# A change to a kernel

A Trainium2 kernel in raw Bass. Each change is traced through the code before it is run; then its result is given, and at the end why.

## The inputs

The reference program's inputs, by name, type and shape:

~~~text
x: float32 [32, 256, 128]
adj: float32 [32, 256, 256]
L0_gnn_w_se: float32 [3, 128]
L0_gnn_b_se: float32 [3]
L0_gnn_conv1_w: float32 [128, 128, 1]
L0_gnn_bn1_g: float32 [128]
L0_gnn_bn1_b: float32 [128]
L0_gnn_bn1_m: float32 [128]
L0_gnn_bn1_v: float32 [128]
L0_gnn_conv2_w: float32 [128, 128, 17]
L0_gnn_bn2_g: float32 [128]
L0_gnn_bn2_b: float32 [128]
L0_gnn_bn2_m: float32 [128]
L0_gnn_bn2_v: float32 [128]
L0_gnn_w_msg: float32 [128, 128]
L0_gnn_b_msg: float32 [128]
L0_gnn_w_ih: float32 [384, 256]
L0_gnn_b_ih: float32 [384]
L0_gnn_w_hh: float32 [384, 128]
L0_gnn_b_hh: float32 [384]
L1_gnn_eps: float32 [1]
L1_gnn_W1: float32 [128, 256]
L1_gnn_b1: float32 [256]
L1_gnn_W2: float32 [256, 128]
L1_gnn_b2: float32 [128]
~~~

## The kernel

This version passes the check below. Parts that the changes do not touch are left out, as marked.

~~~python
import concourse.bass as bass
from concourse import mybir
from contextlib import ExitStack
F32 = mybir.dt.float32
F32R = mybir.dt.float32r
ALU = mybir.AluOpType
ACT = mybir.ActivationFunctionType
BN_EPS = 1e-5
LN_EPS = 1e-5
def build_program(nc, x, adj, w_se, b_se, conv1_w, bn1_g, bn1_b, bn1_m, bn1_v, conv2_w, bn2_g, bn2_b, bn2_m,
                  bn2_v, w_msg, b_msg, w_ih, b_ih, w_hh, b_hh, eps, W1, b1, W2, b2, out):
    B, N, D = x.shape
    HID = W1.shape[1]
    TAPS = conv2_w.shape[2]
    P = 128
    BP = 2
    PAIRS = B // BP
    QUADS = PAIRS // 2
    M = N // 2
    T = BP * N
    TILES = T // P
    PAD = TAPS // 2
    J = N // 4
    JP = J + 5
    HP = 4 * JP
# ... lines 26 to 28 left out
    HALF = 4 * J
    AHEAD = 3
    RING, NAT_RING, T_RING = 4, 3, 5
    SQ = 32
# ... lines 33 to 52 left out
    GATE_R, GATE_Z, GATE_N = range(3)
# ... lines 54 to 57 left out
    BN1, BN2, BIH, BHH, B1 = 0, 4, 8, 11, 14
    VECS = 16
# ... lines 60 to 62 left out
    with ExitStack() as ctx:
        def sb(name, shape, dt=F32):
            return ctx.enter_context(nc.sbuf_tensor(name, shape, dt))
        def sem(name):
            return ctx.enter_context(nc.semaphore(name))
        ps = ctx.enter_context(nc.psum_tensor("ps", [P, 8, 512], F32))
        CV, A1, DA, DB, GR, GNH, GNI, GZ = range(8)
        ident = sb("ident", [P, P])
        conv1_nat = sb("conv1_nat", [P, D])
        late = sb("late", [P, D * TAPS])
# ... lines 73 to 79 left out
        cols = sb("cols", [P, VECS])
# ... lines 81 to 88 left out
        gin2 = sb("gin2", [P, 2, D])
# ... lines 90 to 96 left out
        b_rs = sb("b_rs", [P, 1])
        b_zs = sb("b_zs", [P, 1])
# ... lines 99 to 102 left out
        b2_row = sb("b2_row", [P, D])
        diag = sb("diag", [P, P])
        minus_half = sb("minus_half", [P, 2 * TILES])
        ln_eps = sb("ln_eps", [P, 2 * TILES])
# ... lines 107 to 109 left out
        xT = [sb(f"xT{k}", [P, T]) for k in range(T_RING)]
# ... lines 111 to 114 left out
        last_y2 = g1[:, 0:T].rearrange("c (t f) -> c t f", f=D)
# ... lines 116 to 132 left out
        hidden = sb("hidden", [P, 2, T])
# ... lines 134 to 141 left out
        r_t = sb("r_t", [P, T])
        z_t = sb("z_t", [P, T])
        ghn = sb("ghn", [P, T])
        u = sb("u", [P, T])
        n_t = sb("n_t", [P, T])
        d = sb("d", [P, T])
        yT = sb("yT", [P, T])
        st = sb("st", [P, 2 * TILES, 6])
        mean = sb("mean", [P, 2 * TILES])
        half = sb("half", [P, 2 * TILES])
        sq = sb("sq", [P, 2 * TILES])
        var = sb("var", [P, 2 * TILES])
# ... lines 154 to 159 stand in the diff
        h_hi = sb("h_hi", [P, T], F32R)
        h_lo = sb("h_lo", [P, T], F32R)
        h_plain = v_t[:].rearrange("c v j -> c (v j)")[:, 0:T]
        ident_zero = sem("ident_zero")
        ident_ready = sem("ident_ready")
# ... lines 165 to 200 left out
        out_free = [sem(f"out_free{k}") for k in range(2)]
# ... lines 202 to 211 left out
        r_done = sem("r_done")
        z_done = sem("z_done")
        n_done = sem("n_done")
        y_turned = sem("y_turned")
        agg_done = sem("agg_done")
        hidden0_done = sem("hidden0_done")
        hidden1_done = sem("hidden1_done")
        gin_done = sem("gin_done")
# ... lines 220 to 225 left out
        exp_ready = sem("exp_ready")
# ... lines 227 to 230 left out
        ghn_ready = sem("ghn_ready")
        r_tanh = sem("r_tanh")
        z_tanh = sem("z_tanh")
        n_ready = sem("n_ready")
        x1_ready = sem("x1_ready")
        h_hi_ready = sem("h_hi_ready")
        h_copied = sem("h_copied")
        hidden_ready = sem("hidden_ready")
        out_ready = sem("out_ready")
# ... lines 240 to 253 left out
        u_done = sem("u_done")
        w_ready = sem("w_ready")
        e_ready = sem("e_ready")
        y_ready = sem("y_ready")
        last_d_ready = sem("last_d_ready")
        ln_stats = sem("ln_stats")
        ln_sums = sem("ln_sums")
        ln_terms = sem("ln_terms")
# ... lines 262 to 267 stand in the diff
        lr_built = sem("lr_built")
        d_ready = sem("d_ready")
# ... lines 270 to 275 stand in the diff
        def tile_range(piece):
            return range(2 * piece[0], 2 * (piece[0] + piece[1]))
        def columns_of(piece):
            return slice(N * piece[0], N * (piece[0] + piece[1]))
        def y_bank(n, piece):
            if piece == WHOLE:
                return A1 if n == PAIRS - 1 else GR
            return (GR, CV)[piece[0]]
        def agg_bank(n, piece):
            if piece == WHOLE:
                return GNH if n == PAIRS - 1 else A1
            return (GNI, GZ)[piece[0]]
        def hidden_psum(piece, h):
            if piece == WHOLE:
                return ps[:, DA + h, :]
            return ps[:, ((GNH, GR), (DA, DB))[piece[0]][h], 0:N]
# ... lines 292 to 308 stand in the diff
        assert sum(n for _, _, n in WAVES) == BLOCKS
        def wave_of(block_):
            return 1 + max(n for n, (_, first, _) in enumerate(WAVES) if first <= block_)
        STEPS = 6
        def turn_bank(k):
            return {1: GNH, 2: GR}.get(k, A1)
        POINT_BANK = {minus(0): CV, plus(0): GNI, minus(1): GNH, plus(1): CV, minus(2): GNI, plus(2): CV, INF: GNH}
        def conv1_bank(k):
            if k < AHEAD:
                return GNI if k == 0 else GR
            return CV if k % 2 == 0 else GNI
        def out_tile(i):
            return out_nat[i % 2]
        block = ctx.enter_context(nc.Block())
        @block.sync
        def _(sp):
            def load_x(k):
                if k >= NAT_RING:
                    sp.wait_ge(x_turned, k - NAT_RING + 1)
                sp.dma_start(x_nat[k % NAT_RING][:], x_pairs[k]).then_inc(x_loaded[k % NAT_RING], 16)
            def load_adj(i):
                if i >= 2:
                    sp.wait_ge(adj_turned, i - 1)
                for k in range(P // SQ):
                    for b in range(BP):
                        dst = adj_sq[i % 2][k * SQ:(k + 1) * SQ, b].rearrange("n t (r c) -> n t r c", c=SQ)
                        sp.dma_start(dst, adj_squares[i, k, :, b]).then_inc(adj_loaded[i % 2], 16)
            def store(i):
                sp.wait_ge(out_ready, i + 1)
                sp.dma_start(out_pairs[i], out_tile(i)[:].rearrange("p (b t) d -> p b t d", b=BP))\
                    .then_inc(out_free[i % 2], 16)
            load_x(0)
            sp.dma_start(conv1_nat[:], conv1_w.rearrange("o i k -> o (i k)")).then_inc(conv1_loaded, 16)
            for k, vector in enumerate((bn1_v, bn1_g, bn1_b, bn1_m)):
                sp.dma_start(vecs[BN1 + k:BN1 + k + 1, :], vector.unsqueeze(0)).then_inc(vecs_loaded, 16)
            load_x(1)
            sp.dma_start(msg_nat[:], w_msg).then_inc(msg_loaded, 16)
            sp.dma_start(se_nat[:], w_se).then_inc(msg_loaded, 16)
            load_x(2)
            sp.dma_start(hh_nat[:], w_hh.rearrange("(g o) i -> o g i", g=3)).then_inc(hh_loaded, 16)
            load_adj(0)
            sp.dma_start(ih_nat[:], w_ih.rearrange("(g o) i -> o g i", g=3)).then_inc(ih_loaded, 16)
            sp.dma_start(gin1[:], W1).then_inc(gin_loaded, 16)
            sp.dma_start(gin2[:], W2.rearrange("(h p) d -> p h d", h=2)).then_inc(gin_loaded, 16)
# ... lines 353 to 355 left out
            for i in range(PAIRS):
                if i + AHEAD + NAT_RING < PAIRS:
                    load_x(i + AHEAD + NAT_RING)
                if i + 2 < PAIRS:
                    load_adj(i + 2)
# ... lines 361 to 368 stand in the diff
                sp.wait_ge(out_free[k], 16 * (QUADS + k))
        @block.gpsimd
        def _(pool):
            pool.memset(ident[:], 0.0).then_inc(ident_zero, 1)
# ... lines 373 to 378 left out
            pool.memset(ln_eps[:, LN1_SLOTS], 4 * LN_EPS)
# ... lines 380 to 383 left out
            pool.memset(minus_half[:], -0.5).then_inc(consts_ready, 1)
            for dst, vector in ((bse_row, b_se), (bmsg_row, b_msg), (b2_row, b2), (eps_col, eps)):
                pool.dma_start(dst[:], vector.partition_broadcast(P)).then_inc(rows_loaded, 16)
# ... lines 387 to 392 left out
            pool.tensor_tensor(bn_r[:], bn_t[:], minus_half[:, 0:2], ALU.pow).then_inc(bn_rsqrt, 1)
            pool.wait_ge(bn_ready, 1)
            pool.tensor_tensor(ls[:].rearrange("c p a -> c (p a)"), bn_scale[:, 1:2].to_broadcast([P, 6]),
                               lambdas[:].rearrange("c p a -> c (p a)"), ALU.mult).then_inc(ls_ready, 1)
            def build_lr(k):
                hi, lo = lr[:, :, 0:3], lr[:, :, 6:9]
                if k >= 1:
                    pool.wait_ge(lr_turned, k)
                pool.wait_ge(s_ready, k + 1)
                pool.tensor_tensor(s_sq[:], s_nat[:], s_nat[:], ALU.mult)
                pool.tensor_tensor(lr[:, :, 12:15], s_nat[:], s_nat[:], ALU.mult)
                pool.tensor_copy(hi, s_nat[:]).then_inc(s_hi_ready, 1)
                pool.wait_ge(s_hi_ready, k + 1)
                pool.tensor_tensor(lo, s_nat[:], hi.bitcast(F32), ALU.subtract)
                pool.tensor_tensor(lr[:, :, 15:18], s_sq[:], lr[:, :, 12:15].bitcast(F32),
                                   ALU.subtract).then_inc(s_lo_ready, 1)
                pool.tensor_copy(lr[:, :, 3:6], hi.bitcast(F32))
                for at in (0, 6):
                    pool.tensor_scalar(lr[:, :, S_PAD + at:S_PAD + at + 3], hi.bitcast(F32), -2.0, 0.0,
                                       ALU.mult, ALU.add)
                pool.wait_ge(s_lo_ready, k + 1)
                pool.tensor_tensor(lr[:, :, S_PAD + 18:S_PAD + 24], lr[:, :, 12:18].bitcast(F32),
                                   zeros[:], ALU.add)
                pool.tensor_copy(lr[:, :, 9:12], lo.bitcast(F32))
                for at in (3, 9):
                    ins = pool.tensor_scalar(lr[:, :, S_PAD + at:S_PAD + at + 3], lo.bitcast(F32), -2.0, 0.0,
                                             ALU.mult, ALU.add)
                ins.then_inc(lr_built, 1)
            def scale_shift(n, slots):
                pool.wait_ge(ln_terms, n)
                pool.tensor_tensor(neg_mean[:, slots], mean[:, slots], minus_half[:, slots], ALU.mult)
                pool.wait_ge(ln_var, n)
                pool.tensor_tensor(rstd[:, slots], var[:, slots], minus_half[:, slots], ALU.pow).then_inc(ln_rstd, 1)
# ... lines 426 to 436 stand in the diff
            pool.wait_ge(gin_loaded, 16 * 2)
# ... lines 438 to 461 stand in the diff
            for k, vector in enumerate((bn2_v, bn2_g, bn2_b, bn2_m)):
                act.dma_start(vecs[BN2 + k:BN2 + k + 1, :], vector.unsqueeze(0)).then_inc(vecs_loaded, 16)
            for at, vector in ((BIH, b_ih), (BHH, b_hh), (B1, b1)):
                n = vector.shape[0] // P
                act.dma_start(vecs[at:at + n, :], vector.rearrange("(k c) -> k c", k=n)).then_inc(vecs_loaded, 16)
            def copy_x(k):
                bank = turn_bank(k)
                act.wait_ge(x_turned, k + 1)
                act.activation(x_hi[k % RING][:], ps[:, bank, :], ACT.Copy).then_inc(x_hi_ready, 1)
                act.activation(xT[k % T_RING][:], ps[:, bank, :], ACT.Copy).then_inc(xT_ready, 1)
            def first_conv_out(k):
# ... lines 473 to 476 left out
                src = ps[:, conv1_bank(k), :].rearrange("c (b n) -> c b n", b=BP)
                dst = hs[:, at * HP:(at + BP) * HP].rearrange("c (b n) -> c b n", b=BP)[:, :, PAD:PAD + N]
                act.activation(dst, src, ACT.Relu, bias=bn_shift[:, 0:1], scale=bn_scale[:, 0:1])\
                    .then_inc(h1_ready, 1)
            def shift_x(k):
# ... lines 482 to 484 left out
                act.activation(yc[(k // 2) % 2][:, k % 2, :], xT[k % T_RING][:], ACT.Identity,
                               bias=bn_shift[:, 1:2]).then_inc(xs_ready, 1)
# ... lines 487 to 517 left out
            def conv_first(i):
                act.wait_ge(conv_added, i // 2 + 1)
                if i >= 1:
                    act.wait_ge(z_done, i)
                act.activation(xc_hi[:], yc[(i // 2) % 2][:, i % 2, :], ACT.Relu).then_inc(xc_hi_ready, 1)
            def xn_first(i):
                act.wait_ge(xn_done, i + 1)
                act.activation(xn_hi[:], ps[:, GNI, :], ACT.Copy).then_inc(xn_hi_ready, 1)
            def gate_hidden(i):
                act.wait_ge(xgate_done, i + 1)
                act.activation(ghn[:], ps[:, GNH, :], ACT.Identity, bias=cols[:, BHH + GATE_N:BHH + GATE_N + 1])\
                    .then_inc(ghn_ready, 1)
            def reset_gate(i):
                act.wait_ge(r_done, i + 1)
                act.activation(r_t[:], ps[:, GR, :], ACT.Tanh, bias=b_rs[:], scale=0.5).then_inc(r_tanh, 1)
            def update_gate(i):
# ... lines 534 to 547 stand in the diff
            def agg_first(n):
                act.wait_ge(agg_done, n)
                act.activation(h_hi[:], ps[:, A1, :], ACT.Copy).then_inc(h_hi_ready, 1)
            def agg_copy(n, piece=WHOLE):
# ... lines 552 to 563 stand in the diff
                if i >= 2:
                    act.wait_ge(out_free[i % 2], 16 * (i // 2))
                for t in range(TILES):
                    ins = act.activation(out_tile(i)[:, t, :], y2[:, t, :], ACT.Identity,
                                         bias=shift[:, TILES + t:TILES + t + 1],
                                         scale=rstd[:, TILES + t:TILES + t + 1])
                ins.then_inc(out_ready, 1)
            def copy_wave(n):
                bank, first, blocks = WAVES[n]
# ... lines 573 to 576 left out
            act.activation(conv1_hi[:], ps[:, GZ, 0:P], ACT.Copy).then_inc(conv1_hi_ready, 1)
            copy_x(0)
            act.wait_ge(vecs_turned, 1)
            act.activation(cols[:], ps[:, CV, 0:VECS], ACT.Copy).then_inc(cols_ready, 1)
# ... lines 581 to 587 left out
            act.activation(msgse[:, 0:P + 3], ps[:, GZ, 0:P + 3], ACT.Copy).then_inc(msgse_ready, 1)
# ... lines 589 to 606 left out
            for i in range(PAIRS - 1):
                q, even = i // 2, i % 2 == 0
                ahead = q + 1 if not even and q + 1 < QUADS else None
# ... lines 610 to 660 left out
                reset_gate(i)
                if ahead is not None:
                    v_first(ahead, 2)
                update_gate(i)
                if message(i) is not None:
                    relu_msg(message(i))
            last = PAIRS - 1
            conv_first(last)
            exponential(last)
# ... lines 670 to 694 stand in the diff
                dve.wait_ge(xT_ready, k + 1)
                dve.tensor_tensor(x_lo[k % RING][:], ps[:, turn_bank(k), :], x_hi[k % RING][:].bitcast(F32),
                                  ALU.subtract).then_inc(x_ready, 1)
            def split_wave(n):
                bank, first, blocks = WAVES[n]
                dve.wait_ge(w_hi_ready, n + 1)
                dve.tensor_tensor(w_lo[:, first:first + blocks, :], ps[:, bank, 0:blocks * P],
                                  w_hi[:, first:first + blocks, :].bitcast(F32), ALU.subtract).then_inc(w_split, 1)
            def padded(tile, at, n=2):
                return tile[:, at:at + 4 * VN].rearrange("c (j s) -> c j s", s=4)[:, :, 0:n]
            def v_pair(q, a, step):
# ... lines 706 to 710 left out
                dve.scalar_tensor_tensor(v_t[:, minus(a), :], ev[:, :, 0], -ALPHAS[a], ev[:, :, 1],
                                         ALU.mult, ALU.add).then_inc(v_ready, 1)
            def v_unit_first(q):
# ... lines 714 to 717 left out
                dve.tensor_tensor(ev[:], ev[:], padded(hs, 0), ALU.add).then_inc(v_step, 1)
            def v_differences(q):
                dve.tensor_tensor(g1[:], hs[:, 2:2 + GLEN], hs[:, 0:GLEN], ALU.subtract).then_inc(v_step, 1)
# ... lines 721 to 788 left out
            def turn_adj(i):
                dve.wait_ge(adj_loaded[i % 2], 16 * (P // SQ) * BP * (i // 2 + 1))
                if i < 2:
                    dve.wait_ge(u_ready, 3)
                else:
                    dve.wait_ge(agg_done, i - 1)
                dve.transpose(adjT[i % 2][:].rearrange("c b n -> c (b n)"),
                              adj_sq[i % 2][:].rearrange("c b t n -> c (b t n)")).then_inc(adj_turned, 1)
            def mask(i):
                dve.wait_ge(adj_turned, i + 1)
                dve.wait_ge(exp_ready, i + 1)
                if i >= 1:
                    dve.wait_ge(xn_done, i)
                dve.tensor_tensor(amask[:], adjT[i % 2][:], expd[:], ALU.mult).then_inc(amask_ready, 1)
# ... lines 803 to 813 left out
            def new_gate(i):
                dve.wait_ge(r_tanh, i + 1)
                dve.wait_ge(ghn_ready, i + 1)
                dve.scalar_tensor_tensor(u[:], r_t[:], 1.0, ghn[:], ALU.add, ALU.mult).then_inc(u_done, 1)
                dve.wait_ge(n_done, i + 1)
                dve.wait_ge(u_done, i + 1)
                dve.scalar_tensor_tensor(u[:], u[:], 0.5, ps[:, GNI, :], ALU.mult, ALU.add).then_inc(w_ready, 1)
            def state_out(i):
                dve.wait_ge(z_tanh, i + 1)
                dve.wait_ge(d_ready, i + 1)
                dve.scalar_tensor_tensor(d[:], z_t[:], 1.0, d[:], ALU.add, ALU.mult).then_inc(e_ready, 1)
# ... lines 825 to 834 stand in the diff
                dve.wait_ge(y2_ready, n)
# ... lines 836 to 843 stand in the diff
                dve.tensor_tensor(var[:, slots], st[:, slots, 2], st[:, slots, 5], ALU.add).then_inc(ln_sums, 1)
# ... lines 845 to 851 stand in the diff
                    .then_inc(ln_var, 1)
            def agg_second(n):
                dve.wait_ge(h_hi_ready, n)
                dve.tensor_tensor(h_lo[:], ps[:, A1, :], h_hi[:].bitcast(F32), ALU.subtract).then_inc(h_ready, 1)
            def ln2_residual(n, piece=WHOLE):
                ts = tiles_of(piece)
                dve.wait_ge(gin_done, n)
                dve.wait_ge(x1b_ready, n)
                src = ps[:, out_bank(piece), :].rearrange("c (t f) -> c t f", t=TILES)[:, ts]
                dve.tensor_tensor((y2 if piece == WHOLE else last_y2)[:, ts], src, x1b[:, ts], ALU.add)\
                    .then_inc(y2_ready, 1)
# ... lines 863 to 870 left out
            dve.tensor_tensor(parts_unit[1], taps[:, :, :, 3], taps[:, :, :, 1], ALU.add).then_inc(tap_terms, 1)
# ... lines 872 to 875 left out
            dve.tensor_tensor(u_unit[0], parts_unit[0], parts_unit[1], ALU.subtract).then_inc(u_ready, 1)
# ... lines 877 to 921 left out
            for i in range(PAIRS - 1):
                q, even = i // 2, i % 2 == 0
                ahead = q + 1 if not even and q + 1 < QUADS else None
# ... lines 925 to 966 left out
                else:
# ... lines 968 to 972 left out
                    if ahead is not None:
                        conv_sum(ahead, 0)
                    conv_second(i)
                    if ahead is not None:
                        v_other(ahead, 2)
                new_gate(i)
                if message(i) is not None:
                    message_out(message(i))
                if ahead is not None:
                    v_second(ahead, 2)
                if i >= 1:
# ... lines 984 to 1030 stand in the diff
                pe.matmul(dst, w_hi[:, block_, :], moving_hi, start=start, stop=False)
                pe.matmul(dst, w_hi[:, block_, :], moving_lo, start=False, stop=False)
                return pe.matmul(dst, w_lo[:, block_, :], moving_hi, start=False, stop=stop)
            def gate_product(bank, source, g, moving_hi, moving_lo, start, stop):
                return split_product(ps[:, bank, :], GATE[source] + g, moving_hi[:], moving_lo[:], start, stop)
            def point(q, v):
# ... lines 1037 to 1039 left out
                dst = ps[:, POINT_BANK[v], 0:HALF].rearrange("c (b j) -> c b j", b=4)
# ... lines 1041 to 1044 left out
            def point_minus(q, a):
# ... lines 1046 to 1051 left out
                elif a == 1:
                    if i >= 0:
                        pe.wait_ge(ghn_ready, i + 1)
                    else:
                        pe.wait_ge(rows_ready, 1)
                elif a == 2 and i >= 1:
                    pe.wait_ge(w_ready, i)
                point(q, minus(a)).then_inc(minus_done, 1)
            def point_plus(q, a):
                i = 2 * q + (-1 if a == 0 else 0)
                if q == 0:
                    pe.wait_ge(w_split, wave_of(point_block(plus(a), 3)))
                if a == 0 and i < 0:
                    pe.wait_ge(h1_ready, 1)
                elif a == 0 and i >= 1:
                    pe.wait_ge(w_ready, i)
                elif a == 1:
                    pe.wait_ge(minus_copied, 3 * q + 1)
                    if q >= 1 and 2 * q + 2 < PAIRS:
                        pe.wait_ge(h1_ready, 2 * q + 3)
                elif a == 2:
                    pe.wait_ge(pm_ready, 3 * q + 2)
                point(q, plus(a)).then_inc(plus_done, 1)
# ... lines 1075 to 1080 left out
            def turn_wave(n):
                bank, first, blocks = WAVES[n]
# ... lines 1083 to 1128 left out
            def first_conv(k):
# ... lines 1130 to 1136 left out
                dst, hi, lo = ps[:, conv1_bank(k), :], x_hi[k % RING][:], x_lo[k % RING][:]
# ... lines 1138 to 1202 left out
            def conv_gates(i):
                pe.wait_ge(xc_ready, i + 1)
                for g, bank, done in ((GATE_R, GR, r_done), (GATE_N, GNI, n_done), (GATE_Z, GZ, z_done)):
                    gate_product(bank, FROM_CONV, g, xc_hi, xc_lo, False, True).then_inc(done, 1)
# ... lines 1207 to 1212 left out
            def neighbours(i):
                pe.wait_ge(msg_ready, i + 1)
                pe.wait_ge(amask_ready, i + 1)
                if i % 2 == 0 and head(i) is not None:
# ... lines 1217 to 1219 left out
                batch_products(WHOLE, GNI, msg[i % 2], amask).then_inc(xn_done, 1)
            def turn_y(n, piece=WHOLE):
                bank = y_bank(n, piece)
                pe.wait_ge(y_ready, n)
                for t in tile_range(piece):
# ... lines 1225 to 1231 stand in the diff
                    if head(i + 1) is not None:
                        pe.wait_ge(x_ready, head(i + 1) + 1)
                    elif i >= 1:
                        pe.wait_ge(y2_ready, i)
                batch_products(piece, bank, x1, adjT[i % 2]).then_inc(agg_done, 1)
            def gin_hidden(n, i):
                pe.wait_ge(gin_split, 1)
                pe.wait_ge(h_ready, n)
                pe.wait_ge(exp_ready, i + 1)
                for h, done in ((0, hidden0_done), (1, hidden1_done)):
                    dst, out_cols = hidden_psum(WHOLE, h), slice(h * P, (h + 1) * P)
                    pe.matmul(dst, gin1_hi[:, out_cols], h_hi[:], start=True, stop=False)
                    pe.matmul(dst, gin1_hi[:, out_cols], h_lo[:], start=False, stop=False)
                    pe.matmul(dst, gin1_lo[:, out_cols], h_hi[:], start=False, stop=True).then_inc(done, 1)
            def plain_hidden(n, h, piece=WHOLE):
# ... lines 1247 to 1262 stand in the diff
            pe.wait_ge(conv1_loaded, 16)
            pe.transpose(ps[:, GZ, 0:P], conv1_nat[:], ident[:]).then_inc(conv1_turned, 1)
            turn_x(0)
            pe.wait_ge(vecs_loaded, 16 * 11)
            pe.transpose(ps[:, CV, 0:VECS], vecs[:], ident[0:VECS, 0:VECS]).then_inc(vecs_turned, 1)
# ... lines 1268 to 1276 left out
            pe.transpose(ps[:, GZ, P:P + 3], se_nat[:], ident[0:3, 0:3]).then_inc(msgse_turned, 1)
# ... lines 1278 to 1295 left out
            for i in range(PAIRS - 1):
                q, even = i // 2, i % 2 == 0
                ahead = q + 1 if not even and q + 1 < QUADS else None
                if i >= 1:
                    turn_lr(i)
                if even:
# ... lines 1302 to 1307 stand in the diff
                    pe.wait_ge(h1_ready, 3)
                    turn_wave(6)
                distances(i)
                if head(i) is not None:
                    turn_x(head(i))
                if i == 0:
                    pe.wait_ge(hh_loaded, 16)
                    pe.wait_ge(w_split, 6)
# ... lines 1316 to 1322 stand in the diff
                    first_conv(head(i))
                if i == 0:
                    turn_wave(8)
                    pe.wait_ge(ih_loaded, 16)
                    pe.wait_ge(x_ready, AHEAD + 1)
                    turn_wave(9)
                if even:
                    point_plus(q, 2)
# ... lines 1331 to 1333 left out
                if i == 0:
                    pe.wait_ge(exp_ready, 1)
# ... lines 1336 to 1355 left out
            last = PAIRS - 1
            hi, lo = x_hi[last % RING], x_lo[last % RING]
            distances(last)
            x_gates(last)
            pe.wait_ge(r_tanh, last)
            gate_product(GR, FROM_X, GATE_R, hi, lo, True, False)
            pe.wait_ge(y2_ready, last - 1)
            turn_y(last)
            pe.wait_ge(xc_ready, PAIRS)
            pe.wait_ge(w_ready, last)
            for g, bank in ((GATE_R, GR), (GATE_N, GNI), (GATE_Z, GZ)):
                gate_product(bank, FROM_CONV, g, xc_hi, xc_lo, g == GATE_N, False)
            pe.wait_ge(msg_ready, PAIRS)
# ... lines 1369 to 1386 stand in the diff
                for h in range(2):
                    plain_hidden(PAIRS + k, h, HALVES[k])
            for k in range(BP):
                gin_out(PAIRS + k, HALVES[k])
# ... lines 1391 to 1410 left out
~~~

## The check

Each version is built for the chip and then run in the instruction-level simulator with its race detector on. The run must end, and the outputs must be finite and agree with the reference within bounds. A version can fail by a data race, a semaphore race, a deadlock, NaN or inf, wrong values, a read of memory that it has not written, or a refusal by the build. The simulator fills memory that was never written with NaN and refuses most reads of bytes that still belong to an earlier tile.

## Change 1, to the kernel above

~~~diff
--- before.py
+++ after.py
@@ -154,6 +154,7 @@
         rstd = sb("rstd", [P, 2 * TILES])
         shift = sb("shift", [P, 2 * TILES])
         neg_mean = sb("neg_mean", [P, 2 * TILES])
+        moments = sb("moments", [P, TILES, 2])
         x1 = sb("x1", [P, TILES, D])
         mix_x1 = x1[:].rearrange("c t f -> c (t f)")
         mix = (yT[:, 0:2 * P], u[:, 0:2 * P], mix_x1[:, 0:2 * P], mix_x1[:, 2 * P:4 * P])
@@ -262,6 +263,11 @@
         ln_var = sem("ln_var")
         h_ready = sem("h_ready")
         y2_ready = sem("y2_ready")
+        tail_stats = sem("tail_stats")
+        tail_moments = sem("tail_moments")
+        tail_var = sem("tail_var")
+        tail_x1_ready = sem("tail_x1_ready")
+        tail_hidden_ready = sem("tail_hidden_ready")
         last_out_ready = sem("last_out_ready")
         s_hi_ready = sem("s_hi_ready")
         s_lo_ready = sem("s_lo_ready")
@@ -270,6 +276,7 @@
         ln_rstd = sem("ln_rstd")
         ln_shift = sem("ln_shift")
         x1b_ready = sem("x1b_ready")
+        tail_rstd = sem("tail_rstd")
         WHOLE, HALVES = (0, BP), ((0, 1), (1, 1))
         def tiles_of(piece):
             return slice(2 * piece[0], 2 * (piece[0] + piece[1]))
@@ -292,17 +299,16 @@
         def out_bank(piece):
             return A1 if piece == WHOLE else (GNI, GZ)[piece[0]]
         LN1_SLOTS, LN2_SLOTS, BOTH_SLOTS = slice(0, TILES), slice(TILES, 2 * TILES), slice(0, 2 * TILES)
-        def half_slots(piece):
-            return slice(2 * piece[0], 2 * (piece[0] + piece[1]))
         def head(i):
             return i + AHEAD if i + AHEAD < PAIRS else None
         def message(i):
             return i + 2 if i + 2 < PAIRS else None
         def ln_slots(i):
             return BOTH_SLOTS if i >= 2 else LN1_SLOTS
-        TAIL_LN1 = [PAIRS + k for k in range(BP)]
-        TAIL_LN2_WHOLE = PAIRS + BP
-        TAIL_LN2 = [PAIRS + BP + 1 + k for k in range(BP)]
+        TAIL_LN1_WHOLE = 1
+        TAIL_LN1 = [2 + k for k in range(BP)]
+        TAIL_LN2 = [2 + BP + k for k in range(BP)]
+        TAIL_JOINT_LN2 = PAIRS
         WAVES = [(DA, UNIT, 4), (CV, W16, 1), (DB, UNIT + 4, 4), (A1, DOUBLE, 4), (GZ, DOUBLE + 4, 4),
                  (GZ, HALVED, 4), (GR, HALVED + 4, 4), (GZ, GATE[FROM_X], 3), (GR, INF_TAPS, 4),
                  (A1, GATE[FROM_NMP], 3), (DA, GATE[FROM_CONV], 3)]
@@ -361,8 +367,8 @@
                 if i >= 2:
                     store(i - 2)
             store(PAIRS - 2)
-            for k, ready in enumerate((out_ready, last_out_ready)):
-                sp.wait_ge(ready, (PAIRS, 1)[k])
+            for k in range(BP):
+                sp.wait_ge(last_out_ready, k + 1)
                 sp.dma_start(out_pairs[PAIRS - 1][:, k], out_tile(PAIRS - 1)[:, 2 * k:2 * k + 2, :])\
                     .then_inc(out_free[(PAIRS - 1) % 2], 16)
             for k in range(2):
@@ -426,11 +432,9 @@
                 pool.wait_ge(ln_rstd, n)
                 pool.tensor_tensor(shift[:, slots], neg_mean[:, slots], rstd[:, slots], ALU.mult)\
                     .then_inc(ln_shift, 1)
-            def add_b2(n, piece=WHOLE):
-                ts = tiles_of(piece)
+            def add_b2(n):
                 pool.wait_ge(x1_ready, n)
-                pool.tensor_tensor(x1b[:, ts], x1[:, ts],
-                                   b2_row[:].unsqueeze(1).to_broadcast([P, 2 * piece[1], D]), ALU.add)\
+                pool.tensor_tensor(x1b, x1[:], b2_row[:].unsqueeze(1).to_broadcast([P, TILES, D]), ALU.add)\
                     .then_inc(x1b_ready, 1)
             pool.wait_ge(rows_loaded, 16 * 4)
             build_lr(0)
@@ -438,24 +442,36 @@
             pool.tensor_copy(gin1_hi[:], gin1[:]).then_inc(gin_hi_ready, 1)
             pool.wait_ge(gin_hi_ready, 1)
             pool.tensor_tensor(gin1_lo[:], gin1[:], gin1_hi[:].bitcast(F32), ALU.subtract).then_inc(gin_split, 1)
-            for i in range(PAIRS):
+            for i in range(PAIRS - 1):
                 if i >= 1:
                     scale_shift(i, ln_slots(i))
-                if i + 1 < PAIRS:
-                    build_lr(i + 1)
+                build_lr(i + 1)
                 if i >= 1:
                     add_b2(i)
-                if i + 1 < PAIRS:
-                    pool.wait_ge(n_ready, i + 1)
-                    pool.tensor_tensor(d[:], xT[i % T_RING][:], n_t[:], ALU.subtract).then_inc(d_ready, 1)
-            for k in range(BP):
-                scale_shift(TAIL_LN1[k], tiles_of(HALVES[k]))
+                pool.wait_ge(n_ready, i + 1)
+                pool.tensor_tensor(d[:], xT[i % T_RING][:], n_t[:], ALU.subtract).then_inc(d_ready, 1)
+            def tail_scale(n, piece):
+                ts = tiles_of(piece)
+                pool.wait_ge(tail_var, n)
+                pool.tensor_tensor(rstd[:, ts], moments[:, ts, 1], minus_half[:, ts], ALU.pow).then_inc(tail_rstd, 1)
+            def tail_b2(n, piece):
+                ts = tiles_of(piece)
+                pool.wait_ge(tail_x1_ready, n)
+                pool.tensor_tensor(x1b[:, ts], x1[:, ts],
+                                   b2_row[:].unsqueeze(1).to_broadcast([P, 2 * piece[1], D]), ALU.add)\
+                    .then_inc(x1b_ready, 1)
+            tail_scale(TAIL_LN1_WHOLE, WHOLE)
+            pool.wait_ge(y2_ready, PAIRS - 2)
+            tail_b2(TAIL_LN1_WHOLE, WHOLE)
+            scale_shift(PAIRS - 1, LN2_SLOTS)
+            for k in range(BP):
+                tail_scale(TAIL_LN1[k], HALVES[k])
             pool.wait_ge(y2_ready, PAIRS - 1)
             for k in range(BP):
-                add_b2(PAIRS + k, HALVES[k])
-            scale_shift(TAIL_LN2_WHOLE, LN2_SLOTS)
-            for k in range(BP):
-                scale_shift(TAIL_LN2[k], half_slots(HALVES[k]))
+                tail_b2(TAIL_LN1[k], HALVES[k])
+            scale_shift(TAIL_JOINT_LN2, LN2_SLOTS)
+            for k in range(BP):
+                tail_scale(TAIL_LN2[k], HALVES[k])
         @block.scalar
         def _(act):
             act.dma_start(conv2_nat, conv2_w).then_inc(conv2_loaded, 16)
@@ -534,14 +550,24 @@
                 act.wait_ge(z_done, i + 1)
                 act.activation(z_t[:], ps[:, GZ, :], ACT.Tanh, bias=b_zs[:], scale=-0.5).then_inc(z_tanh, 1)
                 act.wait_ge(w_ready, i + 1)
-                for piece in (WHOLE,) if i + 1 < PAIRS else HALVES:
-                    cs = columns_of(piece)
-                    act.activation(n_t[:, cs], u[:, cs], ACT.Tanh, bias=cols[:, BIH + GATE_N:BIH + GATE_N + 1])\
-                        .then_inc(n_ready, 1)
-            def ln1_apply(n, ln, piece=WHOLE):
-                bank = y_bank(n, piece)
+                act.activation(n_t[:], u[:], ACT.Tanh, bias=cols[:, BIH + GATE_N:BIH + GATE_N + 1]).then_inc(n_ready, 1)
+            def last_reset(k):
+                cs = columns_of(HALVES[k])
+                act.wait_ge(r_done, PAIRS)
+                act.activation(r_t[:, cs], ps[:, GR, cs], ACT.Tanh, bias=b_rs[:], scale=0.5).then_inc(r_tanh, 1)
+            def last_update(k):
+                cs = columns_of(HALVES[k])
+                act.wait_ge(z_done, PAIRS)
+                act.activation(z_t[:, cs], ps[:, GZ, cs], ACT.Tanh, bias=b_zs[:], scale=-0.5).then_inc(z_tanh, 1)
+            def last_new(k):
+                cs = columns_of(HALVES[k])
+                act.wait_ge(w_ready, PAIRS + k)
+                act.activation(n_t[:, cs], u[:, cs], ACT.Tanh, bias=cols[:, BIH + GATE_N:BIH + GATE_N + 1])\
+                    .then_inc(n_ready, 1)
+            def ln1_apply(n, ln):
+                bank = y_bank(n, WHOLE)
                 act.wait_ge(ln_shift, ln)
-                for t in tile_range(piece):
+                for t in range(TILES):
                     ins = act.activation(x1[:, t, :], ps[:, bank, t * P:(t + 1) * P], ACT.Identity,
                                          bias=shift[:, t:t + 1], scale=rstd[:, t:t + 1])
                 ins.then_inc(x1_ready, 1)
@@ -552,12 +578,11 @@
                 cs = columns_of(piece)
                 act.wait_ge(agg_done, n)
                 act.activation(h_plain[:, cs], ps[:, agg_bank(n, piece), cs], ACT.Copy).then_inc(h_copied, 1)
-            def gin_relu(n, piece=WHOLE):
-                cs = columns_of(piece)
+            def gin_relu(n):
                 act.wait_ge(hidden0_done, n)
-                act.activation(hidden[:, 0, cs], hidden_psum(piece, 0), ACT.Relu, bias=cols[:, B1:B1 + 1])
+                act.activation(hidden[:, 0, :], hidden_psum(WHOLE, 0), ACT.Relu, bias=cols[:, B1:B1 + 1])
                 act.wait_ge(hidden1_done, n)
-                act.activation(hidden[:, 1, cs], hidden_psum(piece, 1), ACT.Relu, bias=cols[:, B1 + 1:B1 + 2])\
+                act.activation(hidden[:, 1, :], hidden_psum(WHOLE, 1), ACT.Relu, bias=cols[:, B1 + 1:B1 + 2])\
                     .then_inc(hidden_ready, 1)
             def ln2_apply(i, ln):
                 act.wait_ge(ln_shift, ln)
@@ -670,25 +695,22 @@
             gate_hidden(last)
             act.wait_ge(xn_done, PAIRS)
             act.activation(xn_hi[:], ps[:, CV, :], ACT.Copy).then_inc(xn_hi_ready, 1)
-            ln1_apply(last, last)
-            reset_gate(last)
-            update_gate(last)
             agg_copy(last)
+            for k in range(BP):
+                last_reset(k)
+            for k in range(BP):
+                last_new(k)
+                last_update(k)
+            gin_relu(last)
             ln2_apply(last - 2, last)
-            gin_relu(last)
-            for k in range(BP):
-                ln1_apply(PAIRS + k, TAIL_LN1[k], HALVES[k])
             for k in range(BP):
                 agg_copy(PAIRS + k, HALVES[k])
             for k in range(BP):
-                gin_relu(PAIRS + k, HALVES[k])
-            ln2_apply(PAIRS - 2, TAIL_LN2_WHOLE)
-            act.wait_ge(ln_shift, TAIL_LN2[0])
-            act.wait_ge(out_free[(PAIRS - 1) % 2], 16 * ((PAIRS - 1) // 2))
-            for t in tile_range(HALVES[0]):
-                ins = act.activation(out_tile(PAIRS - 1)[:, t, :], last_y2[:, t, :], ACT.Identity,
-                                     bias=shift[:, t:t + 1], scale=rstd[:, t:t + 1])
-            ins.then_inc(out_ready, 1)
+                cs = columns_of(HALVES[k])
+                act.wait_ge(hidden0_done, PAIRS + k)
+                act.activation(hidden[:, 0, cs], hidden_psum(HALVES[k], 0), ACT.Relu, bias=cols[:, B1:B1 + 1])\
+                    .then_inc(hidden_ready, 1)
+            ln2_apply(PAIRS - 2, TAIL_JOINT_LN2)
         @block.vector
         def _(dve):
             def split_x(k):
@@ -825,10 +847,10 @@
                 dve.wait_ge(e_ready, i + 1)
                 dve.scalar_tensor_tensor(yT[:], xT[i % T_RING][:], 4.0, d[:], ALU.mult, ALU.subtract)\
                     .then_inc(y_ready, 1)
-            def ln1_tiles(n, piece=WHOLE):
-                bank = y_bank(n, piece)
+            def ln1_tiles(n):
+                bank = y_bank(n, WHOLE)
                 dve.wait_ge(y_turned, n)
-                for t in tile_range(piece):
+                for t in range(TILES):
                     ins = dve.bn_stats(st[:, t, :], ps[:, bank, t * P:(t + 1) * P])
                 return ins
             def ln2_tiles(n):
@@ -836,8 +858,7 @@
                 for t in range(TILES):
                     ins = dve.bn_stats(st[:, TILES + t, :], y2[:, t, :])
                 return ins
-            def join_halves(n, slots, ins, eps_slots=None):
-                eps_slots = eps_slots or slots
+            def join_halves(n, slots, ins):
                 ins.then_inc(ln_stats, 1)
                 dve.wait_ge(ln_stats, n)
                 dve.tensor_tensor(half[:, slots], st[:, slots, 1], st[:, slots, 4], ALU.subtract)
@@ -845,7 +866,7 @@
                 dve.tensor_tensor(mean[:, slots], st[:, slots, 1], st[:, slots, 4], ALU.add)
                 dve.wait_ge(ln_sums, n)
                 dve.tensor_tensor(sq[:, slots], half[:, slots], half[:, slots], ALU.mult)
-                dve.scalar_tensor_tensor(var[:, slots], var[:, slots], 1.0 / D, ln_eps[:, eps_slots],
+                dve.scalar_tensor_tensor(var[:, slots], var[:, slots], 1.0 / D, ln_eps[:, slots],
                                          ALU.mult, ALU.add).then_inc(ln_terms, 1)
                 dve.wait_ge(ln_terms, n)
                 dve.scalar_tensor_tensor(var[:, slots], sq[:, slots], 0.25, var[:, slots], ALU.mult, ALU.add)\
@@ -984,47 +1005,81 @@
                     ln2_residual(i)
             last = PAIRS - 1
             conv_second(last)
+            turn_adj(last)
             state_out(last - 1)
-            ln2_tiles(last - 1)
-            ins = ln1_tiles(last)
-            turn_adj(last)
+            def tail_variance(n, piece, tile, eps):
+                ts = tiles_of(piece)
+                for t in tile_range(piece):
+                    ins = dve.bn_stats(st[:, t, :], tile(t))
+                ins.then_inc(tail_stats, 1)
+                dve.wait_ge(tail_stats, n)
+                for t in tile_range(piece):
+                    ins = dve.bn_aggr(moments[:, t, :], st[:, t, :])
+                ins.then_inc(tail_moments, 1)
+                dve.wait_ge(tail_moments, n)
+                dve.tensor_scalar(moments[:, ts, 1], moments[:, ts, 1], eps, None, ALU.add).then_inc(tail_var, 1)
+            def tail_apply(n, piece, dst, src):
+                dve.wait_ge(tail_rstd, n)
+                for t in tile_range(piece):
+                    ins = dve.tensor_scalar(dst[:, t, :], src(t), moments[:, t, 0:1], rstd[:, t:t + 1],
+                                            ALU.subtract, ALU.mult)
+                return ins
+            def y_tiles(n, piece):
+                return lambda t: ps[:, y_bank(n, piece), t * P:(t + 1) * P]
+            dve.wait_ge(y_turned, last)
+            tail_variance(TAIL_LN1_WHOLE, WHOLE, y_tiles(last, WHOLE), 4 * LN_EPS)
             mask(last)
-            join_halves(last, BOTH_SLOTS, ins)
             adj_diagonal(last)
+            dve.wait_ge(agg_done, last - 1)
+            dve.wait_ge(x1b_ready, last - 1)
+            tail_apply(TAIL_LN1_WHOLE, WHOLE, x1, y_tiles(last, WHOLE)).then_inc(tail_x1_ready, 1)
             dve.wait_ge(xn_hi_ready, PAIRS)
             dve.tensor_tensor(xn_lo[:], ps[:, CV, :], xn_hi[:].bitcast(F32), ALU.subtract).then_inc(xn_ready, 1)
-            new_gate(last)
-            for k in range(BP):
-                cs = columns_of(HALVES[k])
-                dve.wait_ge(n_ready, PAIRS + k)
-                dve.wait_ge(z_tanh, PAIRS)
-                last_x = xT[(PAIRS - 1) % T_RING]
+            ins = ln2_tiles(last - 1)
+            join_halves(last, LN2_SLOTS, ins)
+            last_x = xT[last % T_RING]
+            for k in range(BP):
+                n, cs = PAIRS + k, columns_of(HALVES[k])
+                dve.wait_ge(r_tanh, n)
+                dve.wait_ge(ghn_ready, PAIRS)
+                dve.scalar_tensor_tensor(u[:, cs], r_t[:, cs], 1.0, ghn[:, cs], ALU.add, ALU.mult).then_inc(u_done, 1)
+                dve.wait_ge(n_done, PAIRS)
+                dve.wait_ge(u_done, n)
+                dve.scalar_tensor_tensor(u[:, cs], u[:, cs], 0.5, ps[:, GNI, cs], ALU.mult, ALU.add)\
+                    .then_inc(w_ready, 1)
+            for k in range(BP):
+                n, cs = PAIRS + k, columns_of(HALVES[k])
+                dve.wait_ge(n_ready, n)
                 dve.tensor_tensor(d[:, cs], last_x[:, cs], n_t[:, cs], ALU.subtract).then_inc(last_d_ready, 1)
                 dve.wait_ge(last_d_ready, 1 + k)
-                dve.scalar_tensor_tensor(d[:, cs], z_t[:, cs], 1.0, d[:, cs], ALU.add, ALU.mult)\
-                    .then_inc(e_ready, 1)
-                dve.wait_ge(e_ready, PAIRS + k)
+                dve.wait_ge(z_tanh, n)
+                dve.scalar_tensor_tensor(d[:, cs], z_t[:, cs], 1.0, d[:, cs], ALU.add, ALU.mult).then_inc(e_ready, 1)
+                dve.wait_ge(e_ready, n)
                 dve.scalar_tensor_tensor(yT[:, cs], last_x[:, cs], 4.0, d[:, cs], ALU.mult, ALU.subtract)\
                     .then_inc(y_ready, 1)
             for k in range(BP):
-                ins = ln1_tiles(PAIRS + k, HALVES[k])
-                join_halves(TAIL_LN1[k], tiles_of(HALVES[k]), ins)
+                dve.wait_ge(y_turned, PAIRS + k)
+                tail_variance(TAIL_LN1[k], HALVES[k], y_tiles(PAIRS + k, HALVES[k]), 4 * LN_EPS)
+            dve.wait_ge(agg_done, last)
+            dve.wait_ge(x1b_ready, last)
+            for k in range(BP):
+                tail_apply(TAIL_LN1[k], HALVES[k], x1, y_tiles(PAIRS + k, HALVES[k])).then_inc(tail_x1_ready, 1)
             ln2_residual(last)
             ins = ln2_tiles(last)
-            join_halves(TAIL_LN2_WHOLE, LN2_SLOTS, ins)
+            join_halves(TAIL_JOINT_LN2, LN2_SLOTS, ins)
+            for k in range(BP):
+                cs = columns_of(HALVES[k])
+                dve.wait_ge(hidden1_done, PAIRS + k)
+                dve.tensor_scalar(hidden[:, 1, cs], hidden_psum(HALVES[k], 1), cols[:, B1 + 1:B1 + 2], 0.0,
+                                  ALU.add, ALU.max).then_inc(tail_hidden_ready, 1)
             for k in range(BP):
                 ln2_residual(PAIRS + k, HALVES[k])
                 dve.wait_ge(y2_ready, PAIRS + k)
-                for t in tile_range(HALVES[k]):
-                    ins = dve.bn_stats(st[:, t, :], last_y2[:, t, :])
-                join_halves(TAIL_LN2[k], half_slots(HALVES[k]), ins,
-                            slice(TILES, TILES + 2))
-            dve.wait_ge(ln_shift, TAIL_LN2[1])
+                tail_variance(TAIL_LN2[k], HALVES[k], lambda t: last_y2[:, t, :], LN_EPS)
             dve.wait_ge(out_free[(PAIRS - 1) % 2], 16 * ((PAIRS - 1) // 2))
-            for t in tile_range(HALVES[1]):
-                ins = dve.tensor_scalar(out_tile(PAIRS - 1)[:, t, :], last_y2[:, t, :], rstd[:, t:t + 1],
-                                        shift[:, t:t + 1], ALU.mult, ALU.add)
-            ins.then_inc(last_out_ready, 1)
+            for k in range(BP):
+                tail_apply(TAIL_LN2[k], HALVES[k], out_tile(PAIRS - 1), lambda t: last_y2[:, t, :])\
+                    .then_inc(last_out_ready, 1)
         @block.tensor
         def _(pe):
             def split_product(dst, block_, moving_hi, moving_lo, start, stop):
@@ -1225,7 +1280,10 @@
                     ins = pe.transpose(ps[:, bank, t * P:(t + 1) * P], yT[:, t * P:(t + 1) * P], ident[:])
                 ins.then_inc(y_turned, 1)
             def aggregate(n, i, piece=WHOLE):
-                pe.wait_ge(x1_ready, n)
+                if n < PAIRS - 1:
+                    pe.wait_ge(x1_ready, n)
+                else:
+                    pe.wait_ge(tail_x1_ready, n - PAIRS + 2)
                 pe.wait_ge(adj_diag_ready, i + 1)
                 bank = agg_bank(n, piece)
                 if bank == A1:
@@ -1247,16 +1305,19 @@
                 pe.wait_ge(h_copied, n - PAIRS + 2)
                 pe.matmul(hidden_psum(piece, h), gin1[:, h * P:(h + 1) * P], h_plain[:, columns_of(piece)],
                           start=True, stop=True).then_inc((hidden0_done, hidden1_done)[h], 1)
+            def out_tiles(bank, tiles):
+                for t in tiles:
+                    for h in range(2):
+                        ins = pe.matmul(ps[:, bank, t * P:(t + 1) * P], hidden[:, h, t * P:(t + 1) * P],
+                                        gin2[:, h, :], start=(h == 0), stop=(h == 1))
+                return ins
             def gin_out(n, piece=WHOLE):
-                bank = out_bank(piece)
                 pe.wait_ge(hidden_ready, n)
                 if n < PAIRS - 1:
                     pe.wait_ge(h_ready, n)
-                for t in tile_range(piece):
-                    for h in range(2):
-                        ins = pe.matmul(ps[:, bank, t * P:(t + 1) * P], hidden[:, h, t * P:(t + 1) * P],
-                                        gin2[:, h, :], start=(h == 0), stop=(h == 1))
-                ins.then_inc(gin_done, 1)
+                if piece != WHOLE:
+                    pe.wait_ge(tail_hidden_ready, n - PAIRS + 1)
+                out_tiles(out_bank(piece), tile_range(piece)).then_inc(gin_done, 1)
             pe.wait_ge(ident_ready, 1)
             for _ in range(28):
                 pe.transpose(ps[:, GNI, 0:P], ident[:], ident[:])
@@ -1302,6 +1363,8 @@
                     point_plus(q, 1)
                 elif ahead is not None:
                     point_minus(ahead, 0)
+                if i == 1:
+                    point_plus(ahead, 0)
                 if i >= 1:
                     turn_y(i)
                 if i == 0:
@@ -1316,7 +1379,7 @@
                     turn_wave(7)
                 if even:
                     point_minus(q, 2)
-                elif ahead is not None:
+                elif ahead is not None and i > 1:
                     point_plus(ahead, 0)
                 x_gates(i)
                 if head(i) is not None:
@@ -1369,18 +1432,19 @@
             pe.wait_ge(amask_ready, PAIRS)
             pe.wait_ge(pm_ready, 3 * QUADS)
             batch_products(WHOLE, CV, msg[last % 2], amask).then_inc(xn_done, 1)
+            pe.wait_ge(ghn_ready, PAIRS)
+            aggregate(last, last - 1)
             pe.wait_ge(xn_ready, PAIRS)
             for g, bank, done in ((GATE_R, GR, r_done), (GATE_N, GNI, n_done), (GATE_Z, GZ, z_done)):
                 gate_product(bank, FROM_NMP, g, xn_hi, xn_lo, False, True).then_inc(done, 1)
-            pe.wait_ge(ghn_ready, PAIRS)
-            aggregate(last, last - 1)
+            pe.wait_ge(exp_ready, PAIRS)
+            for h in range(2):
+                plain_hidden(last, h)
             turn_y(PAIRS, HALVES[0])
-            pe.wait_ge(exp_ready, PAIRS)
-            plain_hidden(last, 0)
+            pe.wait_ge(hidden_ready, last)
+            out_tiles(out_bank(WHOLE), tile_range(HALVES[0]))
             turn_y(PAIRS + 1, HALVES[1])
-            plain_hidden(last, 1)
-            pe.wait_ge(x1_ready, last)
-            gin_out(last)
+            out_tiles(out_bank(WHOLE), tile_range(HALVES[1])).then_inc(gin_done, 1)
             for k in range(BP):
                 aggregate(PAIRS + k, last, HALVES[k])
             for k in range(BP):
~~~

### Trace

1. Hunks in order.
- Adds `moments` [P, TILES, 2] and semaphores `tail_stats`, `tail_moments`, `tail_var`, `tail_x1_ready`, `tail_hidden_ready`, `tail_rstd`.
- Renumbers the tail constants: LN1 whole 1, LN1 halves 2 and 3, LN2 halves 4 and 5, joint LN2 `PAIRS`.
- SP: both half stores wait `last_out_ready`.
- Pool: the loop stops at `PAIRS - 1`, then `tail_scale`, `tail_b2` and `scale_shift`.
- ACT: gates split by halves, tail LN1 applies removed, `gin_relu(last)` now before `ln2_apply(last - 2, last)`, half ReLU only for h = 0.
- DVE: `tail_variance`, `tail_apply`, `turn_adj(last)` earlier, new gate by halves, half ReLU for h = 1, last output.
- PE: `aggregate` waits on `tail_x1_ready`, `out_tiles` is split around `turn_y`, `aggregate(last, ...)` moves earlier, and `point_plus(ahead, 0)` moves up at i = 1.

2. Are the moments ordered on DVE? `bn_stats` fills st[:, 0:4], the last one increments `tail_stats`, and a wait follows. `bn_aggr` increments `tail_moments`, a wait follows, then eps is added and `tail_var` rises. Pool waits `tail_var` n, writes rstd and raises `tail_rstd`; `tail_apply` waits for it. The sequence n = 1, 2, 3, 4, 5 is the same on both engines. The old value was (M2 sum)/D + 0.25·diff² + eps with 4·LN_EPS in the LN1 slots, and the new one is the variance plus `4 * LN_EPS`, so the numbers agree. The operands are fp32, with one PSUM tensor input and [P,1] scalars.

3. Could Pool overwrite rstd[:, 0:4] while ACT still applies LN1 for n = last-1? `tail_var` 1 follows `dve.wait_ge(y_turned, last)`. PE issues `turn_y(last)` after the loop's aggregate for n = last-1, whose wait is `x1_ready` n. Matmuls complete in program order, as the Trainium skill's TensorE page states, so ACT is finished. `pe.wait_ge(y2_ready, last - 1)` also protects bank A1 before that turn.

4. Is x1 free when `tail_apply` writes it? The whole piece waits `agg_done` last-1 and `x1b_ready` last-1; the halves wait both at last. Both readers, PE and Pool's bias add, are covered. Pool waits `y2_ready` PAIRS-2 before writing x1b, so `ln2_residual(last - 1)` has read it. `x1b_ready` runs PAIRS-2 in the loop, then PAIRS-1, PAIRS, PAIRS+1, as `ln2_residual` expects. The declaration of `x1b`, now passed bare, is left out.

5. Gate counts: the loop ends `r_tanh`, `z_tanh`, `n_ready`, `u_done`, `w_ready` at PAIRS-1. The halves produce PAIRS and PAIRS+1, and DVE waits for n = PAIRS + k. Is there a cycle? ACT issues reset 0, reset 1, new 0, update 0, new 1, update 1; DVE does both u pieces before needing any `n_ready`. ACT's preceding `agg_copy(last)` needs `agg_done` last, which needs `tail_x1_ready` 1; DVE raises that before waiting for `xn_hi_ready`. Nothing closes a loop.

6. Banks. `turn_y(PAIRS)` writes GR after `y_ready` PAIRS; that needs `n_ready` PAIRS, which ACT raises after both resets have read GR. `turn_y(PAIRS + 1)` writes CV, whose readers finished with `xn_ready`. Half aggregates go to GNI and GZ after `tail_x1_ready` 2 and 3, behind DVE's u reads and ACT's two z tanh reads. `out_tiles` writes A1 after the whole LN1 apply has read it, through the aggregate and hidden chain. No conflict appears here.

7. Hidden halves: ACT writes hidden[:, 0, cs] and raises `hidden_ready` to PAIRS + k; DVE writes hidden[:, 1, cs] and raises `tail_hidden_ready` 1, 2. `gin_out` waits for both. PE finished reading the old hidden before its `hidden1_done` increments of PAIRS.

8. Now the reordered ACT lines. `gin_relu(last)` precedes `ln2_apply(last - 2, last)`, which reads `y2[:, t, :]`, with `rstd` and `shift` at TILES + t. That y2 was written by `ln2_residual(last - 1)`. The next writer of the same tensor is DVE's `ln2_residual(last)`, since `(y2 if piece == WHOLE else last_y2)` picks y2. What holds that write until ACT has read? Before the change, `ln2_apply` came before `gin_relu(last)`, so `hidden_ready` last, then `gin_out(last)`, then `gin_done` last carried ACT's read forward. That chain now starts from an instruction ahead of the read.

9. Search for another edge, going back from `ln2_residual(last)`. It waits `gin_done` last and `x1b_ready` last. `gin_done` last comes from the second `out_tiles`; PE's waits before it are `hidden_ready` last (ACT's `gin_relu(last)`), `y_ready` PAIRS and PAIRS+1, `h_copied` 1 and earlier ones. The `y_ready` values rest on `n_ready` and `z_tanh`, all issued by ACT before `gin_relu(last)`. `x1b_ready` last rests on Pool's `tail_b2(TAIL_LN1_WHOLE, WHOLE)`, with no ACT event after `gin_relu`. DVE's own earlier waits are `tail_rstd` 2 and 3, `agg_done` last and `y_turned` PAIRS+1; Pool and PE raise them without looking at `out_ready` or any later ACT increment. ACT's first signals after the read are `out_ready` PAIRS-2 and `h_copied` 2. SP takes the first, and DVE waits on `out_free` only at its very end. `h_copied` 2 feeds `plain_hidden(PAIRS, ...)`, which PE issues after `gin_done` last. So the y2 read by ACT and the y2 write by DVE are unordered.

10. The same hole covers `rstd[:, LN2_SLOTS]` and `shift[:, LN2_SLOTS]`: Pool's `scale_shift(TAIL_JOINT_LN2, LN2_SLOTS)` waits `ln_terms` and `ln_var` PAIRS from DVE and `y2_ready` PAIRS-1, none behind ACT's apply. The engines are independent processors synchronised only through semaphores, by the skill's architecture page, so likely timing gives no order.

11. Remaining places. SP's `last_out_ready` 1, 2 match DVE's increments; `out_ready` ends at PAIRS-1, which `store(PAIRS - 2)` needs. `turn_adj(last)` needs `agg_done` last-1, already implied by the loop's `ln2_residual(last - 1)`. `point_plus(ahead, 0)` at i = 1 waits `w_ready` 1, and the `i > 1` guard stops a second issue; neighbouring GNI uses are partly left out.

12. Weighing: counts and values hold and no deadlock was found. The unordered pair on y2 exists on every schedule as a missing edge, even if ACT usually runs first; the rstd and shift pair follows from the same swap. The forecast is a data race report on y2 between ACT's `ln2_apply(last - 2, last)` and DVE's `ln2_residual(last)`.

Verdict before the run: it fails with a data race (chance of passing: 10 in 100).

### Result

The version failed with a data race.

~~~text
RaceCondition: Single-core race (core 0)
WRITE(late) without proper synchronization with prior op READ(late) which is Activation instruction #459, but this WRITE is only synchronized with Activation instructions through #458.
Prior Instruction I-1676 : ACT Activation wait:S[out_free1]>=96 out=[dt.float32@late_set+1536:[[2176, 128], [1, 128]]] in=[dt.float32@late_set+512:[[2176, 128], [1, 128]], dt.float32@shift_set+4:[[8, 128], [1, 1]], dt.float32@rstd_set+4:[[8, 128], [1, 1]], 0] func=ActivationFunctionType.Identity 
Current Instruction I-3139 : DVE TensorTensor wait:S[x1b_ready]>=15 out=[dt.float32@late_set+512:[[2176, 128], [1, 512]]] in=[dt.float32@ps_set+512:[[4096, 128], [1, 512]], dt.float32@late_set:[[2176, 128], [1, 512]]] op=AluOpType.add  update:S[y2_ready]++1
~~~

## Trying a fix

Steps 8 and 9 found it: Activation #459, waiting `out_free1` >= 96, is `ln2_apply(last - 2, last)` reading y2; I-3139, waiting `x1b_ready` >= 15, is `ln2_residual(last)`, covered only through #458. DVE needs `out_ready` at `last - 1`; this keeps the new ACT order and covers step 10 too.

~~~diff
--- before.py
+++ after.py
@@ -1065,4 +1065,5 @@
             for k in range(BP):
                 tail_apply(TAIL_LN1[k], HALVES[k], x1, y_tiles(PAIRS + k, HALVES[k])).then_inc(tail_x1_ready, 1)
+            dve.wait_ge(out_ready, last - 1)
             ln2_residual(last)
             ins = ln2_tiles(last)
~~~

ACT raises `out_ready` to `last - 1` after its fourth y2 read, so the write follows it. Pool's joint `scale_shift` waits for later DVE increments, which protects rstd and shift. ACT's apply itself waits only for `ln_shift` last and an older store's `out_free`, and what stands ahead of it on ACT needs nothing from `ln2_residual(last)`, so no cycle appears, and the next `out_ready` increment comes later on the same engine. The risk is another race in the half tail, hidden so far; its printed banks and counts hold. Chance of passing: 86 in 100.

The patched version passed the check.

The pass confirms that the added wait closes the reported pair and that no second fault follows in the simulator; the patched version was not run on a chip. The patch cures the fault and keeps the new ACT order. It gives up only the freedom of DVE's `ln2_residual(last)`, and of what DVE issues after it, to start before ACT's apply is through.

## Why change 1 failed

By the Trainium skill's architecture page, engines run in parallel and meet only through semaphores. Before the change the apply stood ahead of `gin_relu(last)`, so `hidden_ready` last and then `gin_done` last carried its read to DVE. Unsynchronised access is a real hazard by that page: if the apply were held up, for instance on `out_free1`, a chip could overwrite `y2` before ACT reads it; not run.

The trace in hindsight. The forecast was right. Steps 8 and 9 decided it: the swap in 8, then the search in 9, which found no ACT event after `gin_relu(last)` behind `gin_done` last, `x1b_ready` last or DVE's earlier waits.

Step 10's second hole, `rstd` and `shift` in `LN2_SLOTS`, is not in the message. The patched version lacks it: Pool's `scale_shift(TAIL_JOINT_LN2, LN2_SLOTS)` waits for `ln_terms` PAIRS, which DVE raises after the added wait. Step 3 leans on the loop's `aggregate` call and step 4 on the declaration of `x1b`, both left out; step 11 leaves GNI around `point_plus` partly unseen. The patched version's pass opens no doubt there in the simulator.

To carry over. When an instruction that signals is moved ahead of a read on the same engine, check whether the buffer's next writer was held only through that signal, and look for another increment, on the read itself or on a later compute instruction of its engine, that the writer waits for directly or through other engines.
